# A change to a kernel

A Trainium2 kernel in raw Bass. Each change is traced through the code before it is run; then its result is given, and at the end why.

## The inputs

From the reference program:

~~~python
kernel_name = 'mk_prb_d1_jaxref_r8_9b9305'
~~~

The reference program's inputs, by name, type and shape:

~~~text
L0_attn_X: float32 [2, 1024, 256]
L0_attn_W_in: float32 [768, 256]
L0_attn_b_in: float32 [768]
L0_attn_W_out: float32 [256, 256]
L0_attn_b_out: float32 [256]
L0_ffn_gate_w: float32 [64, 256]
L0_ffn_gate_up_proj: float32 [64, 256, 192]
L0_ffn_down_proj: float32 [64, 96, 256]
L0_ffn_shared_gate_w: float32 [192, 256]
L0_ffn_shared_up_w: float32 [192, 256]
L0_ffn_shared_down_w: float32 [256, 192]
~~~

## The kernel

This version passes the check below. Parts that the changes do not touch are left out, as marked.

~~~python
from contextlib import ExitStack
import concourse.bass as bass
from concourse import mybir
F32 = mybir.dt.float32
F32R = mybir.dt.float32r
U32 = mybir.dt.uint32
I32 = mybir.dt.int32
ALU = mybir.AluOpType
ACT = mybir.ActivationFunctionType
AX_X = mybir.AxisListType.X
P = 128
D = 256
KD = D // P
T = 2048
NT = T // P
NG = 4
TG = NT // NG
GT = TG * P
SEQ_TILES = NT // 2
ROT = D // 2
E = 64
TOPK = 6
CAP = 64
I = 96
SI = 2 * I
NP = E // 2
NW = 3
ROW = D + E
SUMROWS = T + CAP
QKV = 3 * D
SH0 = QKV
WCOLS = SH0 + 2 * SI
EPS = 1e-5
LOWEST = -87.3
PADDED = 1.0
CHOSEN = 2.0
EARLY_T = 11
POOL_T = 6
SLOTS_T = 7
WARM_UP = 44
SCALE_AT = (4, 8)
PART = 2
B_CHUNK = (0, 1)
B_CHUNK6 = (0, 1, 4, 5, 6, 7)
B_LOGITS = (2, 3)
B_SLOTS = 3
B_GXT = 0
B_H = 1
B_EO = (2, 3)
B_QK = (4, 5)
B_V = 6
B_A = 7
B_SH = (4, 5, 6)
B_SHD = 7
B_QT = (4, 5)
B_OUT = (6, 7)
FILL = [[] for _ in range(NP)]
for _t in range(EARLY_T, NT):
    FILL[_t - EARLY_T] += [("qkv", _t)]
_at = NT - EARLY_T
FILL[_at + SCALE_AT[0]] += [("scale", 0)]
FILL[_at + SCALE_AT[1]] += [("scale", 1)]
for _g in range(NG):
    for _b in range(3):
        FILL[_at + 4 * _g + _b] += [("up", _g, _b)]
    FILL[_at + 4 * _g + 3] += [("hid", _g)]
    FILL[_at + 4 * _g + 4] += [("split", _g)]
    _i = _at + 4 * _g + (6 if _g < NG - 1 else 5)
    FILL[_i] += [("down", 2 * _g)]
    FILL[_i + 1] += [("down", 2 * _g + 1)]
_at += 4 * NG + 2
for _t in range(NT):
    FILL[_t] += [("rotq", _t)]
    FILL[_at + _t * (NP - _at) // NT] += [("qt", _t)]
def build(nc, X, W_in, b_in, W_out, b_out, gate_w, gate_up, down, sh_gate, sh_up, sh_down,
          cos_t, sin_t, out, rows, sums):
    x_d = X.rearrange("b s d -> (b s) d").rearrange("(n p) d -> p n d", p=P)
    out_d = out.rearrange("b s d -> (b s) d").rearrange("(n p) d -> p n d", p=P)
    rows_d = rows.rearrange("(n p) c -> p n c", p=P)
    order = [("norm", 0), ("gate", 0), ("x", 0), ("x", 1), ("norm", 1), ("x", 2), ("x", 3), ("logits", 0)]
    order += [("resid", 0), ("resid", 1), ("norm", 2), ("w", 0), ("x", 4), ("x", 5), ("w", 1), ("resid", 2), ("logits", 1), ("x", 6), ("x", 7)]
    order += [("bias", 0), ("exp", 0), ("logits", 2), ("w", 2), ("resid", 3), ("exp", 1), ("logits", 3), ("exp", 2)]
    order += [("qkv", 0), ("key", 0), ("key", 1), ("exp", 3), ("w", 3), ("w", 4), ("qkv", 1), ("sd", 0), ("wo", 0)]
    order += [("qkv", t) for t in range(2, SLOTS_T)] + [("slots", 0)] + [("qkv", t) for t in range(SLOTS_T, EARLY_T - 1)]
    chunks = [c for c in order if c[0] in ("gate", "x", "w", "key", "sd", "wo")]
    number = {c: n for n, c in enumerate(chunks)}
    before_qkv = [c for c in order[:order.index(("qkv", 0))] if c in number]
    bank_of = {c: B_CHUNK6[n % 6] if c in before_qkv else B_CHUNK[n % 2] for n, c in enumerate(chunks)}
    freed = {c: max([m + 1 for m, d in enumerate(chunks[:n]) if bank_of[d] == bank_of[c]], default=0)
             for n, c in enumerate(chunks)}
    def lows(n):
        return sum(c[0] in ("gate", "x") for c in chunks[:n])
    with ExitStack() as ctx:
        def sb(name, shape, dt=F32):
            return ctx.enter_context(nc.sbuf_tensor(name, shape, dt))
        def sem(name):
            return ctx.enter_context(nc.semaphore(name))
        x = sb("x", [P, NT, D])
        scores = sb("scores", [P, NT, E])
        xT_hi = sb("xT_hi", [P, KD, T], F32R)
        xT_lo = sb("xT_lo", [P, KD, T], F32R)
        w_raw = sb("w_raw", [P, 12, D])
        sd_raw = sb("sd_raw", [P, KD, SI])
        wT_hi = sb("wT_hi", [P, KD, WCOLS], F32R)
        wT_lo = sb("wT_lo", [P, KD, WCOLS], F32R)
        gateT = sb("gateT", [P, KD, 2 * E], F32R)
        lg = sb("lg", [P, 2, TG, E])
        woT = sb("woT", [P, KD, D])
        woA = sb("woA", [P, 2, KD, D])
        woA_hi = sb("woA_hi", [P, 2, KD, D], F32R)
        woA_lo = sb("woA_lo", [P, 2, KD, D], F32R)
        sdT_hi = sb("sdT_hi", [P, 2, D], F32R)
        sdT_lo = sb("sdT_lo", [P, 2, D], F32R)
        ident = sb("ident", [P, P])
        ones = sb("ones", [P, P], F32R)
        bias_hl = sb("bias_hl", [P, QKV + D], F32R)
        cos = sb("cos", [P, SEQ_TILES, ROT])
        sin = sb("sin", [P, SEQ_TILES, ROT])
        stats = sb("stats", [P, NT, 6])
        mv = sb("mv", [P, NT, 2])
        var = sb("var", [P, NT])
        rstd = sb("rstd", [P, NT])
        nmr = sb("nmr", [P, NT])
        minus_half = sb("minus_half", [P, TG])
        kconst_i = sb("kconst_i", [P, NT], I32)
        kconst = sb("kconst", [P, NT])
        cpart_i = sb("cpart_i", [P, 1], I32)
        cpart = sb("cpart", [P, 1])
        base = sb("base", [P, 1])
        best = sb("best", [P, NT, 8])
        best_sh = sb("best_sh", [P, TG, 8])
        shifted = sb("shifted", [P, 2, TG, E + 2])
        marked = sb("marked", [P, TG, E + 2])
        expo = sb("expo", [P, 2, TG, E])
        esum = sb("esum", [P, NT])
        einv = sb("einv", [P, NT])
        cand = sb("cand", [P, CAP])
        other = sb("other", [E, CAP])
        slots = sb("slots", [E, 2, CAP])
        keyc = sb("keyc", [P, NP])
        tokf = sb("tokf", [P, NP])
        padc = sb("padc", [P, NP])
        from_row = sb("from_row", [P, NP], U32)
        to_row = sb("to_row", [P, NP], U32)
        q = sb("q", [P, NT, D])
        k = sb("k", [P, 3, D])
        v = sb("v", [P, 3, D])
        ksq = sb("ksq", [P, D])
        rot_q = sb("rot_q", [P, 2, ROT])
        rot_k = sb("rot_k", [P, 2, ROT])
        kv = sb("kv", [P, POOL_T, D])
        ss = sb("ss", [P, NT])
        ssm = sb("ssm", [P, NT])
        rnorm = sb("rnorm", [P, NT])
        acol = sb("acol", [P, 4])
        sh_sg = sb("sh_sg", [P, 2, GT])
        sh_hid = sb("sh_hid", [P, 2, GT])
        sh_hi = sb("sh_hi", [P, 2, GT], F32R)
        sh_lo = sb("sh_lo", [P, GT], F32R)
        sh_hi1 = sb("sh_hi1", [P, GT], F32R)
        qT_hi = sb("qT_hi", [P, 2, KD, P], F32R)
        qT_lo = sb("qT_lo", [P, 2, KD, P], F32R)
        gu = sb("gu", [P, NW, 2, KD, 2 * I])
        dn = sb("dn", [I, NW, 2, D])
        gx = sb("gx", [P, 4, ROW])
        gxT = sb("gxT", [P, 2, KD, P])
        sg = sb("sg", [P, I])
        hid = sb("hid", [P, I])
        hidT = sb("hidT", [I, P])
        wsl = sb("wsl", [P, 4])
        eo = sb("eo", [P, 4, D])
        spare = sb("spare", [P, 1])
        zeros = sb("zeros", [P, D])
        w_stage = sh_hid
        acc = lg[:, :, :, :].rearrange("p a t e -> p a (t e)")
        xn = q
        bias = gx[:, :, :].rearrange("p r c -> p (r c)")[:, 0:QKV + D]
        key = woA[:, :, :, :].rearrange("p s k d -> p (s k d)").rearrange("p (j h e) -> p j h e", h=2, e=E)
        keyT = eo[:, :, :].rearrange("p r d -> p (r d)")
        ps = ctx.enter_context(nc.psum_tensor("ps", [P, 8, 512], F32))
        x_in = [sem(f"x_in{g}") for g in range(NG)]
        gate_in = sem("gate_in")
        win_in = sem("win_in")
        wout_in = sem("wout_in")
        sh_in = sem("sh_in")
        sd_in = sem("sd_in")
        table_in = sem("table_in")
        bias_in = sem("bias_in")
        ident_ok = sem("ident_ok")
        iota_ok = sem("iota_ok")
        vconst_ok = sem("vconst_ok")
        vstep = sem("vstep")
        gstep = sem("gstep")
        var_ok = sem("var_ok")
        rstd_ok = sem("rstd_ok")
        nmr_ok = sem("nmr_ok")
        xn_ok = sem("xn_ok")
        resid_ok = sem("resid_ok")
        chunk_ok = sem("chunk_ok")
        hi_ok = sem("hi_ok")
        lo_ok = sem("lo_ok")
        wlo_ok = sem("wlo_ok")
        logits_ok = sem("logits_ok")
        lg_ok = sem("lg_ok")
        shifted_ok = sem("shifted_ok")
        exp_ok = sem("exp_ok")
        einv_ok = sem("einv_ok")
        marked_ok = sem("marked_ok")
        scores_ok = sem("scores_ok")
        xn_out = [sem(f"xn_out{g}") for g in range(NG)]
        scores_out = sem("scores_out")
        zero_out = sem("zero_out")
        bias_hi_ok = sem("bias_hi_ok")
        bias_ok = sem("bias_ok")
        sdb_ok = sem("sdb_ok")
        qkv_ok = sem("qkv_ok")
        qkv_copied = sem("qkv_copied")
        v_copied = sem("v_copied")
        qrot_ok = sem("qrot_ok")
        kv_ok = sem("kv_ok")
        rnorm_ok = sem("rnorm_ok")
        a_ok = sem("a_ok")
        aT_ok = sem("aT_ok")
        acol_ok = sem("acol_ok")
        woa_ok = sem("woa_ok")
        slots_ok = sem("slots_ok")
        slotsT_ok = sem("slotsT_ok")
        index_ok = sem("index_ok")
        shup_ok = sem("shup_ok")
        silu_ok = sem("silu_ok")
        shid_ok = sem("shid_ok")
        shhi_ok = sem("shhi_ok")
        shlo_ok = sem("shlo_ok")
        shd_ok = sem("shd_ok")
        shadd_ok = sem("shadd_ok")
        qt_ok = sem("qt_ok")
        qhi_ok = sem("qhi_ok")
        qlo_ok = sem("qlo_ok")
        dense_ok = sem("dense_ok")
        dadd_ok = sem("dadd_ok")
        gu_in = [sem(f"gu_in{r}") for r in range(NW)]
        dn_in = [sem(f"dn_in{r}") for r in range(NW)]
        gx_in = [sem(f"gx_in{r}") for r in range(4)]
        gtr_ok = sem("gtr_ok")
        gxT_ok = sem("gxT_ok")
        up_ok = sem("up_ok")
        sg_ok = sem("sg_ok")
        hid_ok = sem("hid_ok")
        ht_ok = sem("ht_ok")
        hidT_ok = sem("hidT_ok")
        wsl_ok = sem("wsl_ok")
        down_ok = sem("down_ok")
        eo_ok = sem("eo_ok")
        scattered = sem("scattered")
        sum_in = [sem(f"sum_in{g}") for g in range(NT // PART)]
        half_sum = sem("half_sum")
        total_ok = sem("total_ok")
        out_done = sem("out_done")
        block = ctx.enter_context(nc.Block())
        def tiles(g):
            return range(TG * g, TG * g + TG)
        def logits(t):
            j = t % TG
            return ps[:, B_LOGITS[t // TG % 2], 2 * E * j:2 * E * j + 2 * E]
        def w_cols(n):
            return slice(2 * P * n, min(2 * P * n + 2 * P, WCOLS))
        def rotate(eng, done, a, tmp, c, s):
            pairs = a[:, 0:ROT].rearrange("p (h two) -> p h two", two=2)
            done(eng.tensor_tensor(tmp[:, 0, :], a[:, 0:ROT], c, ALU.mult))
            done(eng.tensor_tensor(tmp[:, 1, :].rearrange("p (h two) -> p h two", two=2), pairs[:, :, ::-1],
                                   s.rearrange("p (h two) -> p h two", two=2), ALU.mult))
            return eng.tensor_tensor(a[:, 0:ROT], tmp[:, 0, :], tmp[:, 1, :], ALU.add)
        def tables(t):
            return cos[:, t % SEQ_TILES, :], sin[:, t % SEQ_TILES, :]
        def rotate_k(eng, done, t):
            eng.wait_ge(qkv_copied, t + 1)
            done(rotate(eng, done, k[:, t % 3, :], rot_k, *tables(t)))
            if t >= POOL_T:
                eng.wait_ge(a_ok, t - POOL_T + 1)
            eng.tensor_tensor(kv[:, t % POOL_T, :], k[:, t % 3, :], v[:, t % 3, :], ALU.mult).then_inc(kv_ok, 1)
        @block.sync
        def _(sp):
            sp.dma_start(w_raw[0:E, 11, :], gate_w).then_inc(gate_in, 16)
            for g in range(NG):
# ... lines 285 to 290 left out
            def weights(i):
                if i >= NW:
                    sp.wait_ge(up_ok, i - NW + 1)
                for e in range(2):
                    sp.dma_start(gu[:, i % NW, e, :, :],
                                 gate_up[2 * i + e].rearrange("(p k) n -> p k n", k=KD)).then_inc(gu_in[i % NW], 16)
                if i >= NW:
                    sp.wait_ge(down_ok, i - NW + 1)
                sp.dma_start(dn[:, i % NW, :, :], down[2 * i:2 * i + 2].rearrange("e i d -> i e d")).then_inc(dn_in[i % NW], 16)
# ... lines 300 to 340 left out
        def _(pool):
            steps = [0]
            def done(ins):
                steps[0] += 1
                ins.then_inc(gstep, 1)
                pool.wait_ge(gstep, steps[0])
# ... lines 347 to 357 left out
            def rstds(g):
                pool.wait_ge(var_ok, g + 1)
                s = slice(TG * g, TG * g + TG)
                pool.tensor_tensor(rstd[:, s], var[:, s], minus_half[:, :], ALU.pow).then_inc(rstd_ok, 1)
            def residual(g):
                pool.wait_ge(xn_ok, TG * g + TG)
                s = slice(TG * g, TG * g + TG)
                pool.tensor_tensor(x[:, s, :], x[:, s, :], xn[:, s, :], ALU.add).then_inc(resid_ok, 1)
            def group_scores(g):
                pool.wait_ge(exp_ok, TG * g + TG)
                pool.wait_ge(einv_ok, g + 1)
                s = slice(TG * g, TG * g + TG)
                pool.tensor_tensor(scores[:, s, :], expo[:, g % 2, :, :],
                                   einv[:, s].unsqueeze(2).to_broadcast([P, TG, E]), ALU.mult).then_inc(scores_ok, 1)
# ... lines 372 to 384 left out
            def inverse_norms(t, n):
                pool.wait_ge(qkv_copied, t + n)
                done(pool.tensor_scalar(ssm[:, t:t + n], ss[:, t:t + n], 1e-24, None, ALU.max))
                pool.tensor_tensor(rnorm[:, t:t + n], ssm[:, t:t + n], minus_half[:, 0:1].to_broadcast([P, n]),
                                   ALU.pow).then_inc(rnorm_ok, n)
            n_low = n_scores = n_resid = 0
            for g in range(NG):
                rstds(g)
            for c in order:
                if c[0] == "resid":
                    residual(c[1])
                    n_resid += 1
                elif c[0] == "exp":
                    group_scores(c[1])
                    n_scores += 1
                elif c[0] in ("w", "sd"):
                    weight_low(n_low, c)
                    n_low += 1
                elif c[0] == "bias":
# ... lines 404 to 411 left out
                    pool.wait_ge(bias_ok, 1)
                elif c[0] == "qkv":
                    if c[1] == 0:
                        pool.wait_ge(table_in, 32)
# ... lines 416 to 419 left out
            def gather(i):
                if i >= 4:
                    pool.wait_ge(gtr_ok, i - 3)
                    pool.wait_ge(wsl_ok, 2 * (i - 3))
                pool.indirect_dma_start(gx[:, i % 4, :], None, rows[:, :],
                                        bass.IndirectOffsetOnAxis(ap=from_row[:, i:i + 1], axis=0),
                                        bounds_check=T - 1, oob_is_err=False).then_inc(gx_in[i % 4], 16)
# ... lines 427 to 430 left out
            for i in range(4):
                gather(i)
            for t in range(POOL_T, EARLY_T, 2):
                inverse_norms(t, min(2, EARLY_T - t))
            gather(4)
            gather(5)
            pool.wait_ge(zero_out, 48)
            for i in range(NP):
                if i + 6 < NP:
                    gather(i + 6)
                for f in FILL[i - 1] if i else []:
                    if f[0] == "qkv":
                        inverse_norms(f[1], 1)
                pool.wait_ge(eo_ok, i + 1)
# ... lines 445 to 451 left out
        def _(act):
# ... lines 453 to 466 left out
            n_low = 0
            for c in order:
                if c[0] in ("gate", "x", "w", "key", "sd", "wo"):
                    n = number[c]
                    bank = ps[:, bank_of[c], :]
# ... lines 472 to 492 left out
                elif c[0] == "bias":
                    act.wait_ge(bias_in, 64)
                    act.wait_ge(vconst_ok, 5)
                    act.activation(bias_hl[0:33, :], bias[0:33, :], ACT.Copy).then_inc(bias_hi_ok, 1)
                elif c[0] == "sd":
                    act.wait_ge(wlo_ok, n_low - 1)
                    b2 = bank.rearrange("p (k m) -> p k m", k=2)
# ... lines 500 to 511 left out
                    act.activation(spare[:, :], ident[:, 0:1], ACT.Silu)
                elif c[0] == "wo":
                    act.activation(woT[:, :, :], bank.rearrange("p (k m) -> p k m", k=KD), ACT.Copy).then_inc(hi_ok, 1)
                elif c[0] == "key":
                    act.activation(keyT[:, 4 * P * c[1]:4 * P * c[1] + 4 * P], bank, ACT.Copy).then_inc(hi_ok, 1)
                elif c[0] == "exp":
                    g = c[1]
                    if g >= 2:
                        act.wait_ge(scores_ok, g - 1)
                    for j in range(TG):
                        t = TG * g + j
                        act.wait_ge(shifted_ok, t + 1)
                        act.activation(expo[:, g % 2, j, :], shifted[:, g % 2, j, 0:E], ACT.Exp,
                                       accum_out=esum[:, t:t + 1]).then_inc(exp_ok, 1)
                elif c[0] == "qkv":
                    qkv_copy(c[1])
            def gxT_copy(i):
                act.wait_ge(gtr_ok, i + 1)
                if i >= 2:
                    act.wait_ge(up_ok, i - 1)
                act.activation(gxT[:, i % 2, :, :], ps[:, B_GXT, 0:D].rearrange("p (k c) -> p k c", k=KD),
                               ACT.Copy).then_inc(gxT_ok, 1)
            def silu(i):
                act.wait_ge(up_ok, i + 1)
                if i:
                    act.wait_ge(hid_ok, i)
                act.activation(sg[:, :], ps[:, B_H, 0:I], ACT.Silu).then_inc(sg_ok, 1)
            def q_high(t):
                act.wait_ge(qt_ok, t + 1)
                if t >= 2:
                    act.wait_ge(dense_ok, t - 1)
                act.activation(qT_hi[:, t % 2, :, :], ps[:, B_QT[t % 2], 0:D].rearrange("p (k c) -> p k c", k=KD),
                               ACT.Copy).then_inc(qhi_ok, 1)
            gxT_copy(0)
            qkv_copy(EARLY_T - 1)
            silu(0)
            gxT_copy(1)
            for i in range(NP):
# ... lines 550 to 554 left out
                act.activation(hidT[:, :], ps[0:I, B_GXT, D:D + P], ACT.Copy).then_inc(hidT_ok, 1)
                qts = [f[1] for f in FILL[i] if f[0] == "qt"]
                for t in qts[:1]:
                    q_high(t)
                if i + 1 < NP:
                    silu(i + 1)
                for f in FILL[i]:
                    if f[0] == "qkv":
                        qkv_copy(f[1])
                    elif f[0] == "hid":
# ... lines 565 to 570 left out
                    elif f[0] == "split":
# ... lines 572 to 578 left out
                        act.activation(sh_hi[0:SI - P, 1, :], sh_hid[0:SI - P, 1, :], ACT.Copy).then_inc(shhi_ok, 1)
                for t in qts[1:]:
                    q_high(t)
            for n in range(NT // PART):
# ... lines 583 to 585 left out
        def passes(hi_a, lo_a, hi_b, lo_b):
            return ((hi_a, hi_b), (hi_a, lo_b), (lo_a, hi_b))
        @block.tensor
        def _(pe):
# ... lines 590 to 612 left out
            pe.wait_ge(gate_in, 16)
            for c in order:
                if c[0] in ("gate", "x", "w", "key", "sd", "wo"):
                    n = number[c]
                    bank = ps[:, bank_of[c], :]
# ... lines 618 to 630 left out
                elif c[0] == "w":
# ... lines 632 to 638 left out
                    tr.then_inc(chunk_ok, 1)
                elif c[0] == "sd":
                    pe.wait_ge(sd_in, 16)
                    for b in range(2):
                        pe.transpose(bank[:, P * b:P * b + P], sd_raw[:, b, 0:P], ident[:, :])
                        tr = pe.transpose(bank[0:SI - P, D + P * b:D + P * b + P], sd_raw[:, b, P:SI], ident[:, :])
                    tr.then_inc(chunk_ok, 1)
                elif c[0] == "wo":
                    pe.wait_ge(wout_in, 16)
                    for kd in range(KD):
# ... lines 649 to 651 left out
                    tr.then_inc(chunk_ok, 1)
                elif c[0] == "key":
                    pe.wait_ge(marked_ok, NG)
                    for j in range(4):
                        tr = pe.transpose(bank[:, P * j:P * j + P],
                                          key[:, 4 * c[1] + j, :, :].rearrange("p h e -> p (h e)"), ident[:, :])
                    tr.then_inc(chunk_ok, 1)
                elif c[0] == "logits":
# ... lines 660 to 670 left out
                    mm.then_inc(logits_ok, 1)
                elif c[0] == "qkv":
                    project(c[1])
                elif c[0] == "slots":
                    pe.wait_ge(slots_ok, 1)
                    pe.transpose(ps[:, B_SLOTS, 0:E], slots[:, :, :].rearrange("e two c -> e (two c)"),
                                 ident[0:E, 0:E]).then_inc(slotsT_ok, 1)
            def gx_transposes(i):
                pe.wait_ge(gx_in[i % 4], 16 * (i // 4 + 1))
                if i:
                    pe.wait_ge(gxT_ok, i)
                if i >= 3:
                    pe.wait_ge(hidT_ok, i - 2)
                for kd in range(KD):
                    tr = pe.transpose(ps[:, B_GXT, 0:D][:, P * kd:P * kd + P], gx[:, i % 4, kd:D:KD], ident[:, :])
                tr.then_inc(gtr_ok, 1)
            def shared_up(g, b):
                if b == 0 and g == 0:
                    pe.wait_ge(qkv_copied, NT)
                elif b == 0:
                    pe.wait_ge(shid_ok, 2 * g)
                cols = slice(SH0 + P * b, SH0 + P * b + P)
                mms = [(w[:, kd, cols], xx[:, kd, GT * g:GT * g + GT])
                       for kd in range(KD) for w, xx in passes(wT_hi, wT_lo, xT_hi, xT_lo)]
                for m, (a, r) in enumerate(mms):
                    mm = pe.matmul(ps[:, B_SH[b], :], a, r, start=(m == 0), stop=(m == len(mms) - 1))
                mm.then_inc(shup_ok, 1)
# ... lines 698 to 716 left out
            def q_transposes(t):
                pe.wait_ge(qrot_ok, t + 1)
                pe.wait_ge(shid_ok, 2 * NG)
                if t >= 2:
                    pe.wait_ge(qhi_ok, t - 1)
                    pe.wait_ge(qlo_ok, t - 1)
                for kd in range(KD):
                    tr = pe.transpose(ps[:, B_QT[t % 2], 0:D][:, P * kd:P * kd + P], q[:, t, P * kd:P * kd + P], ident[:, :])
                tr.then_inc(qt_ok, 1)
# ... lines 726 to 740 left out
            def up(i):
                pe.wait_ge(gxT_ok, i + 1)
                pe.wait_ge(gu_in[i % NW], 32 * (i // NW + 1))
                if i:
                    pe.wait_ge(hid_ok, i)
                for kd in range(KD):
                    for e in range(2):
                        mm = pe.matmul(ps[CAP * e:CAP * e + CAP, B_H, 0:2 * I], gxT[:, i % 2, kd, CAP * e:CAP * e + CAP],
                                       gu[:, i % NW, e, kd, :], start=(kd == 0), stop=(kd == KD - 1))
                mm.then_inc(up_ok, 1)
            gx_transposes(0)
            project(EARLY_T - 1)
            up(0)
            gx_transposes(1)
            for i in range(NP):
                if i + 2 < NP:
                    gx_transposes(i + 2)
                qts = [f[1] for f in FILL[i] if f[0] == "qt"]
                for t in qts[:1]:
                    q_transposes(t)
                pe.wait_ge(hid_ok, i + 1)
                pe.transpose(ps[0:I, B_GXT, D:D + P], hid[:, :], ident[:, :]).then_inc(ht_ok, 1)
                if i + 1 < NP:
                    up(i + 1)
                for f in FILL[i]:
                    if f[0] == "qkv":
                        project(f[1])
                    elif f == ("scale", 0):
# ... lines 769 to 775 left out
                    elif f[0] == "down":
                        shared_down(f[1])
                for t in qts[1:]:
                    q_transposes(t)
                for t in qts:
                    if t:
                        dense(t - 1)
# ... lines 783 to 786 left out
                if i >= 2:
                    pe.wait_ge(eo_ok, i - 1)
                for e in range(2):
                    mm = pe.matmul(ps[CAP * e:CAP * e + CAP, B_EO[i % 2], 0:D], hidT[:, CAP * e:CAP * e + CAP],
                                   dn[:, i % NW, e, :], start=True, stop=True)
                mm.then_inc(down_ok, 1)
        @block.vector
        def _(dve):
            steps = [0]
            def step(ins):
                steps[0] += 1
                ins.then_inc(vstep, 1)
                return steps[0]
            def done(ins):
                dve.wait_ge(vstep, step(ins))
            def layer_stats(g):
                dve.wait_ge(x_in[g], 16)
                for t in tiles(g):
                    n = step(dve.bn_stats(stats[:, t, :], x[:, t, :]))
                dve.wait_ge(vstep, n)
                for t in tiles(g):
                    n = step(dve.bn_aggr(mv[:, t, :], stats[:, t, :]))
                dve.wait_ge(vstep, n)
                dve.tensor_scalar(var[:, TG * g:TG * g + TG], mv[:, TG * g:TG * g + TG, 1], EPS, None,
                                  ALU.add).then_inc(var_ok, 1)
            def minus_mean(g):
                s = slice(TG * g, TG * g + TG)
                dve.wait_ge(rstd_ok, g + 1)
                dve.scalar_tensor_tensor(out=nmr[:, s], in0=mv[:, s, 0], scalar=-1.0, in1=rstd[:, s],
                                         op0=ALU.mult, op1=ALU.mult).then_inc(nmr_ok, 1)
            def normalise(g):
                dve.wait_ge(rstd_ok, g + 1)
                dve.wait_ge(xn_ok, TG * g)
                for t in tiles(g):
                    dve.tensor_scalar(xn[:, t, :], x[:, t, :], mv[:, t, 0:1], rstd[:, t:t + 1],
                                      ALU.subtract, ALU.mult).then_inc(xn_ok, 1)
            def low_part(c):
                n = number[c]
                bank = ps[:, bank_of[c], :]
                dve.wait_ge(hi_ok, n + 1)
                if c[0] == "gate":
                    dve.tensor_tensor(gateT[:, :, E:2 * E], bank[:, 0:KD * E].rearrange("p (k e) -> p k e", k=KD),
                                      gateT[:, :, 0:E].bitcast(F32), ALU.subtract).then_inc(lo_ok, 1)
                else:
                    g, kd = c[1] // 2, c[1] % 2
                    s = slice(GT * g, GT * g + GT)
                    dve.tensor_tensor(xT_lo[:, kd, s], bank, xT_hi[:, kd, s].bitcast(F32), ALU.subtract).then_inc(lo_ok, 1)
            def choose(g):
                dve.wait_ge(logits_ok, g + 1)
                if g >= 2:
                    dve.wait_ge(shifted_ok, TG * (g - 1))
                halves = ps[:, B_LOGITS[g % 2], :].rearrange("p (t h e) -> p t h e", h=2, e=E)
                done(dve.tensor_copy(lg[:, g % 2, :, :], halves[:, :, 0, :]))
                dve.tensor_tensor(lg[:, g % 2, :, :], lg[:, g % 2, :, :], halves[:, :, 1, :], ALU.add).then_inc(lg_ok, 1)
                dve.wait_ge(lg_ok, g + 1)
                for j, t in enumerate(tiles(g)):
                    n = step(dve.max(best[:, t, :], lg[:, g % 2, j, :]))
                dve.wait_ge(vstep, n)
                if g >= 2:
                    dve.wait_ge(exp_ok, TG * (g - 1))
                for j, t in enumerate(tiles(g)):
                    dve.tensor_scalar(shifted[:, g % 2, j, 0:E], lg[:, g % 2, j, :], best[:, t, 0:1], LOWEST,
                                      ALU.subtract, ALU.max).then_inc(shifted_ok, 1)
                s = slice(TG * g, TG * g + TG)
                done(dve.tensor_tensor(best_sh[:, :, 0:TOPK], best[:, s, 0:TOPK],
                                       best[:, s, 0:1].to_broadcast([P, TG, TOPK]), ALU.subtract))
                done(dve.tensor_scalar(best_sh[:, :, 0:TOPK], best_sh[:, :, 0:TOPK], LOWEST, None, ALU.max))
                dve.wait_ge(shifted_ok, TG * g + TG)
                for j in range(TG):
                    n = step(dve.match_replace(marked[:, j, :], best_sh[:, j, :], shifted[:, g % 2, j, :], CHOSEN))
                dve.wait_ge(vstep, n)
                j0 = TG * g % SEQ_TILES
                dve.scalar_tensor_tensor(out=key[:, j0:j0 + TG, g // 2, :], in0=marked[:, :, 0:E], scalar=CHOSEN,
                                         in1=kconst[:, s].unsqueeze(2).to_broadcast([P, TG, E]),
                                         op0=ALU.is_equal, op1=ALU.mult).then_inc(marked_ok, 1)
            def invert_sums(g):
                s = slice(TG * g, TG * g + TG)
                dve.wait_ge(exp_ok, TG * g + TG)
                dve.reciprocal(einv[:, s], esum[:, s]).then_inc(einv_ok, 1)
            dve.memset(zeros[:, :], 0.0).then_inc(vconst_ok, 1)
            dve.memset(bias[0:33, :], 0.0).then_inc(vconst_ok, 1)
            n = step(dve.memset(shifted[:, :, :, E:E + 2], PADDED))
            n = step(dve.memset(best_sh[:, :, TOPK:8], PADDED))
            dve.memset(bias_hl[:, :].bitcast(F32), 0.0).then_inc(vconst_ok, 1)
            n = step(dve.memset(ones[:, :].bitcast(F32), 1.0))
            dve.memset(sdT_lo[SI - P:P, 1, :].bitcast(F32), 0.0).then_inc(vconst_ok, 1)
            dve.memset(sh_hi1[SI - P:P, :].bitcast(F32), 1.0).then_inc(vconst_ok, 1)
            dve.wait_ge(iota_ok, 1)
            n = step(dve.tensor_copy(kconst[:, :], kconst_i[:, :]))
            n = step(dve.tensor_copy(cpart[:, :], cpart_i[:, :]))
            dve.wait_ge(vstep, n)
            layer_stats(0)
            layer_stats(1)
            minus_mean(0)
            layer_stats(2)
            minus_mean(1)
            low_part(("gate", 0))
            low_part(("x", 0))
            low_part(("x", 1))
            layer_stats(3)
            minus_mean(2)
            low_part(("x", 2))
            low_part(("x", 3))
            normalise(3)
            choose(0)
            low_part(("x", 4))
            low_part(("x", 5))
            choose(1)
            low_part(("x", 6))
            low_part(("x", 7))
            invert_sums(0)
            choose(2)
            invert_sums(1)
            choose(3)
            invert_sums(2)
            dve.wait_ge(hi_ok, number[("key", 1)] + 1)
            for r in range(CAP // 8):
                done(dve.max(cand[:, 8 * r:8 * r + 8], keyT[:, :]))
                if r + 1 < CAP // 8:
                    done(dve.match_replace(keyT[:, :], cand[:, 8 * r:8 * r + 8], keyT[:, :], -1.0))
                if r == 0:
                    invert_sums(3)
            done(dve.tensor_copy(other[:, :], cand[E:2 * E, ::-1]))
            for copy in range(2):
                n = step(dve.tensor_tensor(slots[:, copy, :], cand[0:E, :], other[:, :], ALU.max))
            dve.wait_ge(vstep, n)
            dve.sem_inc(slots_ok, 1)
            dve.wait_ge(slotsT_ok, 1)
            slotsT = ps[:, B_SLOTS, 0:E].rearrange("c (i two) -> c i two", two=2)
            n = step(dve.tensor_copy(keyc[0:CAP, :], slotsT[0:CAP, :, 0]))
            done(dve.tensor_copy(keyc[CAP:P, :], slotsT[CAP:P, :, 1]))
            n = step(dve.tensor_scalar(tokf[:, :], keyc[:, :], -1.0, float(T), ALU.mult, ALU.add))
            done(dve.tensor_scalar(padc[:, :], keyc[:, :], 0.0, cpart[:, :], ALU.is_equal, ALU.mult))
            n = step(dve.tensor_scalar(from_row[:, :], tokf[:, :], float(T - 1), None, ALU.min))
            done(dve.scalar_tensor_tensor(out=to_row[:, :], in0=padc[:, :], scalar=base[:, :], in1=keyc[:, :],
                                          op0=ALU.add, op1=ALU.subtract))
            dve.sem_inc(index_ok, 1)
            def scale_wout(s):
                if s == 0:
                    dve.wait_ge(aT_ok, 1)
                    dve.wait_ge(hi_ok, number[("wo", 0)] + 1)
                    dve.tensor_copy(acol[:, :], ps[:, B_A, 0:4]).then_inc(acol_ok, 1)
                    dve.wait_ge(acol_ok, 1)
                for kd in range(KD):
                    a = acol[:, 2 * s + kd:2 * s + kd + 1]
                    n = step(dve.tensor_scalar(woA[:, s, kd, :], woT[:, kd, :], a, None, ALU.mult))
                dve.wait_ge(vstep, n)
                done(dve.tensor_copy(woA_hi[:, s, :, :], woA[:, s, :, :]))
                dve.tensor_tensor(woA_lo[:, s, :, :], woA[:, s, :, :], woA_hi[:, s, :, :].bitcast(F32),
                                  ALU.subtract).then_inc(woa_ok, 1)
            dve.wait_ge(table_in, 32)
            dve.wait_ge(kv_ok, POOL_T)
            def accumulate(t):
                s = t // SEQ_TILES
                dve.wait_ge(kv_ok, t + 1)
                dve.wait_ge(rnorm_ok, t + 1)
                if t:
                    dve.wait_ge(a_ok, t)
                if t % SEQ_TILES == 0:
                    dve.tensor_scalar(acc[:, s, :], kv[:, t % POOL_T, :], rnorm[:, t:t + 1], None, ALU.mult).then_inc(a_ok, 1)
                else:
                    dve.scalar_tensor_tensor(out=acc[:, s, :], in0=kv[:, t % POOL_T, :], scalar=rnorm[:, t:t + 1],
                                             in1=acc[:, s, :], op0=ALU.mult, op1=ALU.add).then_inc(a_ok, 1)
            for t in range(POOL_T):
                accumulate(t)
            for t in range(POOL_T, EARLY_T - 1):
                rotate_k(dve, done, t)
                if t - POOL_T >= 2:
                    accumulate(t - 2)
            def take_scores(i):
                dve.wait_ge(gx_in[i % 4], 16 * (i // 4 + 1))
                if i >= 4:
                    dve.wait_ge(hid_ok, i - 3)
                for e in range(2):
                    s = slice(CAP * e, CAP * e + CAP)
                    dve.tensor_copy(wsl[s, i % 4:i % 4 + 1], gx[s, i % 4, D + 2 * i + e:D + 2 * i + e + 1]).then_inc(wsl_ok, 1)
            def hidden(i):
                dve.wait_ge(sg_ok, i + 1)
                dve.wait_ge(wsl_ok, 2 * i + 2)
                if i:
                    dve.wait_ge(ht_ok, i)
                dve.scalar_tensor_tensor(out=hid[:, :], in0=sg[:, :], scalar=wsl[:, i % 4:i % 4 + 1],
                                         in1=ps[:, B_H, I:2 * I], op0=ALU.mult, op1=ALU.mult).then_inc(hid_ok, 1)
            def output(i):
                dve.wait_ge(down_ok, i + 1)
                if i >= 4:
                    dve.wait_ge(scattered, 16 * (i - 3))
                dve.tensor_copy(eo[:, i % 4, :], ps[:, B_EO[i % 2], 0:D]).then_inc(eo_ok, 1)
            def q_low(t):
                dve.wait_ge(qhi_ok, t + 1)
                if t >= 2:
                    dve.wait_ge(dense_ok, t - 1)
                dve.tensor_tensor(qT_lo[:, t % 2, :, :], ps[:, B_QT[t % 2], 0:D].rearrange("p (k c) -> p k c", k=KD),
                                  qT_hi[:, t % 2, :, :].bitcast(F32), ALU.subtract).then_inc(qlo_ok, 1)
            def add_dense(t):
                dve.wait_ge(dense_ok, t + 1)
                dve.wait_ge(shadd_ok, NT // 2)
                dve.tensor_tensor(x[:, t, :], ps[:, B_OUT[t % 2], 0:D], x[:, t, :], ALU.add).then_inc(dadd_ok, 1)
            take_scores(0)
            take_scores(1)
            rotate_k(dve, done, EARLY_T - 1)
            hidden(0)
            for t in range(EARLY_T - 3, EARLY_T):
                accumulate(t)
            for i in range(NP):
                if i:
                    output(i - 1)
                for f in FILL[i - 2] if i >= 2 else []:
                    if f[0] == "qkv":
                        accumulate(f[1])
                for f in FILL[i - 1] if i else []:
                    if f[0] == "qkv":
                        rotate_k(dve, done, f[1])
                    elif f[0] == "down":
                        t2 = f[1]
                        xx = x[:, 2 * t2:2 * t2 + 2, :]
                        dve.wait_ge(shd_ok, t2 + 1)
                        dve.wait_ge(resid_ok, NG)
                        dve.tensor_tensor(xx, ps[:, B_SHD, :].rearrange("p (n d) -> p n d", n=2), xx,
                                          ALU.add).then_inc(shadd_ok, 1)
                if i + 2 < NP:
                    take_scores(i + 2)
                qts = [f[1] for f in FILL[i] if f[0] == "qt"]
                for t in qts[:1]:
                    q_low(t)
                if i + 1 < NP:
                    hidden(i + 1)
                for f in FILL[i]:
                    if f[0] == "scale":
                        scale_wout(f[1])
                    elif f[0] == "rotq":
                        t = f[1]
                        dve.wait_ge(qkv_copied, t + 1)
                        if t:
                            dve.wait_ge(qrot_ok, t)
                        rotate(dve, done, q[:, t, :], rot_q, *tables(t)).then_inc(qrot_ok, 1)
                    elif f[0] == "hid":
                        g = f[1]
                        dve.wait_ge(silu_ok, 2 * g + 1)
                        if g:
                            dve.wait_ge(shhi_ok, 2 * g)
                            dve.wait_ge(shlo_ok, 2 * g)
                        dve.tensor_tensor(sh_hid[:, 0, :], sh_sg[:, 0, :], ps[:, B_SH[2], :], ALU.mult).then_inc(shid_ok, 1)
                        dve.wait_ge(silu_ok, 2 * g + 2)
                        dve.tensor_tensor(sh_hid[0:SI - P, 1, :], sh_sg[0:SI - P, 1, :], ps[SI - P:P, B_SH[1], :],
                                          ALU.mult).then_inc(shid_ok, 1)
                    elif f[0] == "split":
                        g = f[1]
                        dve.wait_ge(shhi_ok, 2 * g + 1)
                        if g:
                            dve.wait_ge(shd_ok, 2 * g)
                        dve.tensor_tensor(sh_lo[:, :], sh_hid[:, 0, :], sh_hi[:, 0, :].bitcast(F32),
                                          ALU.subtract).then_inc(shlo_ok, 1)
                        dve.wait_ge(shhi_ok, 2 * g + 2)
                        dve.tensor_tensor(sh_hi[SI - P:P, 1, :], sh_hid[0:SI - P, 1, :],
                                          sh_hi[0:SI - P, 1, :].bitcast(F32), ALU.subtract).then_inc(shlo_ok, 1)
                for t in qts:
                    if t > qts[0]:
                        q_low(t)
                    if t >= 2:
                        add_dense(t - 2)
            add_dense(NT - 2)
            output(NP - 1)
            add_dense(NT - 1)
            dve.wait_ge(dadd_ok, NT)
            for n in range(NT // PART):
                s = slice(PART * n, PART * n + PART)
                dve.wait_ge(sum_in[n], 32)
                dve.tensor_tensor(x[:, s, :], x[:, s, :], q[:, s, :], ALU.add).then_inc(half_sum, 1)
                dve.wait_ge(half_sum, n + 1)
                dve.tensor_tensor(x[:, s, :], x[:, s, :], w_raw[:, PART * (n % 4):PART * (n % 4) + PART, :],
                                  ALU.add).then_inc(total_ok, 1)
_INS = ['L0_attn_X', 'L0_attn_W_in', 'L0_attn_b_in', 'L0_attn_W_out', 'L0_attn_b_out', 'L0_ffn_gate_w',
        'L0_ffn_gate_up_proj', 'L0_ffn_down_proj', 'L0_ffn_shared_gate_w', 'L0_ffn_shared_up_w',
        'L0_ffn_shared_down_w']
_OUTS = [((2, 1024, 256), 'float32')]
def rope_tables(seq, rot):
    import numpy as _np
    inv = (1.0 / _np.float32(10000.0) ** (_np.arange(0, rot, 2, dtype=_np.float32) / _np.float32(rot))).astype(_np.float32)
    angle = _np.repeat(_np.arange(seq, dtype=_np.float32)[:, None] * inv[None, :], 2, axis=-1)
    sign = _np.where(_np.arange(rot) % 2 == 0, _np.float32(-1), _np.float32(1))
    return _np.cos(angle).astype(_np.float32), (_np.sin(angle) * sign).astype(_np.float32)
def kernel(**inputs):
    import numpy as _np
    import concourse.bacc as _bacc
    from concourse import mybir as _mybir
    from concourse.bass_utils import run_bass_kernel_spmd as _run
    nc = _bacc.Bacc("TRN2", target_bir_lowering=False, num_devices=1)
    arrays, args = {}, []
    named = [(name, _np.ascontiguousarray(inputs[name])) for name in _INS]
    named += list(zip(("cos_table", "sin_table"), rope_tables(1024, 128)))
    for name, a in named:
        arrays[f"in_{name}_dram"] = a
        args.append(nc.dram_tensor(f"in_{name}_dram", a.shape, _mybir.dt.from_np(a.dtype), kind="ExternalInput").ap())
    for i, (shape, dtype) in enumerate(_OUTS):
        dt = _mybir.dt.from_np(_np.dtype(dtype))
        args.append(nc.dram_tensor(f"out_{i}_dram", shape, dt, kind="ExternalOutput").ap())
    rows = nc.dram_tensor("token_rows", (T, ROW), _mybir.dt.float32, kind="Internal").ap()
    sums = nc.dram_tensor("expert_sums", (2 * SUMROWS, D), _mybir.dt.float32, kind="Internal").ap()
    build(nc, *args, rows, sums)
    r = _run(nc, [arrays], core_ids=[0])
    return r.results[0]["out_0_dram"]
~~~

## The check

Each version is built for the chip and then run in the instruction-level simulator with its race detector on. The run must end, and the outputs must be finite and agree with the reference within bounds. A version can fail by a data race, a semaphore race, a deadlock, NaN or inf, wrong values, a read of memory that it has not written, or a refusal by the build. The simulator fills memory that was never written with NaN and refuses most reads of bytes that still belong to an earlier tile.

## Change 1, to the kernel above

~~~diff
--- before.py
+++ after.py
@@ -36,7 +36,7 @@
 CHOSEN = 2.0
 EARLY_T = 11
 POOL_T = 6
-SLOTS_T = 7
+SLOTS_T = 8
 WARM_UP = 44
 SCALE_AT = (4, 8)
 PART = 2
@@ -80,8 +80,9 @@
     order = [("norm", 0), ("gate", 0), ("x", 0), ("x", 1), ("norm", 1), ("x", 2), ("x", 3), ("logits", 0)]
     order += [("resid", 0), ("resid", 1), ("norm", 2), ("w", 0), ("x", 4), ("x", 5), ("w", 1), ("resid", 2), ("logits", 1), ("x", 6), ("x", 7)]
     order += [("bias", 0), ("exp", 0), ("logits", 2), ("w", 2), ("resid", 3), ("exp", 1), ("logits", 3), ("exp", 2)]
-    order += [("qkv", 0), ("key", 0), ("key", 1), ("exp", 3), ("w", 3), ("w", 4), ("qkv", 1), ("sd", 0), ("wo", 0)]
-    order += [("qkv", t) for t in range(2, SLOTS_T)] + [("slots", 0)] + [("qkv", t) for t in range(SLOTS_T, EARLY_T - 1)]
+    order += [("qkv", 0), ("key", 0), ("key", 1), ("exp", 3), ("qkv", 1), ("qkv", 2), ("w", 3), ("qkv", 3), ("w", 4)]
+    order += [("qkv", 4), ("sd", 0), ("qkv", 5), ("wo", 0)]
+    order += [("qkv", t) for t in range(6, SLOTS_T)] + [("slots", 0)] + [("qkv", t) for t in range(SLOTS_T, EARLY_T - 1)]
     chunks = [c for c in order if c[0] in ("gate", "x", "w", "key", "sd", "wo")]
     number = {c: n for n, c in enumerate(chunks)}
     before_qkv = [c for c in order[:order.index(("qkv", 0))] if c in number]
@@ -984,13 +985,18 @@
                 dve.tensor_tensor(x[:, t, :], ps[:, B_OUT[t % 2], 0:D], x[:, t, :], ALU.add).then_inc(dadd_ok, 1)
             take_scores(0)
             take_scores(1)
+            accumulate(EARLY_T - 3)
+            hidden(0)
             rotate_k(dve, done, EARLY_T - 1)
-            hidden(0)
-            for t in range(EARLY_T - 3, EARLY_T):
-                accumulate(t)
+            accumulate(EARLY_T - 2)
+            accumulate(EARLY_T - 1)
             for i in range(NP):
                 if i:
                     output(i - 1)
+                qts = [f[1] for f in FILL[i] if f[0] == "qt"]
+                for t in qts[:1]:
+                    if t >= 2:
+                        add_dense(t - 2)
                 for f in FILL[i - 2] if i >= 2 else []:
                     if f[0] == "qkv":
                         accumulate(f[1])
@@ -1006,7 +1012,6 @@
                                           ALU.add).then_inc(shadd_ok, 1)
                 if i + 2 < NP:
                     take_scores(i + 2)
-                qts = [f[1] for f in FILL[i] if f[0] == "qt"]
                 for t in qts[:1]:
                     q_low(t)
                 if i + 1 < NP:
@@ -1040,9 +1045,8 @@
                         dve.wait_ge(shhi_ok, 2 * g + 2)
                         dve.tensor_tensor(sh_hi[SI - P:P, 1, :], sh_hid[0:SI - P, 1, :],
                                           sh_hi[0:SI - P, 1, :].bitcast(F32), ALU.subtract).then_inc(shlo_ok, 1)
-                for t in qts:
-                    if t > qts[0]:
-                        q_low(t)
+                for t in qts[1:]:
+                    q_low(t)
                     if t >= 2:
                         add_dense(t - 2)
             add_dense(NT - 2)
~~~

### Trace

1. The diff, in order.
 - `SLOTS_T` 7 → 8: PE's slots transpose (bank 3, `slots_ok`, `slotsT_ok`) moves behind `("qkv", 7)`.
 - `order`: w3, w4, sd and wo are spread between qkv 1 to 5. This touches banks 0/1 and 4 to 6, `chunk_ok`, `hi_ok`, `wlo_ok`, `w_stage`, `kv_ok` and `qkv_copied`.
 - DVE prologue: `accumulate(8)`, `hidden(0)`, `rotate_k(10)`, `accumulate(9)`, `accumulate(10)`. This touches `acc`, `kv`, `hid`, `a_ok`, `hid_ok` and `kv_ok`.
 - DVE loop: `add_dense(t - 2)` for the first qt of an iteration moves up to just behind `output(i - 1)`. This touches banks 6/7, `x`, `dense_ok`, `shadd_ok` and `dadd_ok`.
 - `qts` is computed earlier, and the tail loop covers `qts[1:]` only.

2. Chunk numbering. Ahead of qkv 0 stand gate, x0 to x7, w0, w1 and w2: 12 chunks, n = 0 to 11. Afterwards key0 = 12, key1 = 13, w3 = 14, w4 = 15, sd = 16, wo = 17, in the same relative order as before. `number`, `bank_of` (bank 0 for even n, 1 for odd n) and `freed` are therefore unchanged.

3. Do the earlier projections need w3 or w4? `w_cols(n)` gives w2 columns 512 to 767 and w3 columns from 768, which is `SH0`. The q, k and v columns end at QKV = 768, so the data are ready with w2. The body of `project` is left out.

4. Does the interleaving block ACT against Pool? ACT's sd has `act.wait_ge(wlo_ok, n_low - 1)`. If n_low counts the five w chunks, that is 4, the low part of w3. Pool does w3 after qkv 2 and before qkv 3; its qkv 2 needs `qkv_copied` 3, which ACT gives before its own w3. ACT reaches sd after copying qkv 4. The printed waits form no cycle. `qkv_copy` and `weight_low` are left out, so their own waits are not judged.

5. Slots behind qkv 7. `k` has three slots. Copies up to t = 8 reuse slots freed by kv 0 to 5, which Pool makes because POOL_T = 6. DVE's first own `rotate_k(6)` comes after `slotsT_ok`, and only the slot of copy 9 depends on it. PE's project 7 precedes that need, so bank 3 and `slots_ok` show no cycle. DVE waits for `slotsT_ok` before reading bank 3.

6. DVE prologue. The preceding loop runs `rotate_k` 6 to 9 and `accumulate` 6 and 7, so `a_ok` is 8.
 - `accumulate(8)` needs `kv_ok` 9 (10 issued), `rnorm_ok` 9 and `a_ok` 8. Pool's `inverse_norms(8, 2)` waits `qkv_copied` 10, and ACT's copy 9 needs nothing later than kv 6.
 - `hidden(0)` needs `sg_ok` 1. ACT runs copy 10 and then `silu(0)`; PE runs project 10 and then `up(0)`. Neither needs kv 10, since copy 10 reuses slot 1, freed by kv 7.
 - `rotate_k(10)` writes kv slot 4 under `a_ok` 5, already met. `accumulate(9)` and `accumulate(10)` follow with `a_ok` 9 and 10. The order 8, 9, 10 is kept, and the `a_ok` wait closes the same-engine read of `acc`.

7. Where do the qts lie? The first `_at` is 16 − 11 = 5; the second is 5 + 16 + 2 = 23. `FILL[23 + t * 9 // 16]` gives FILL[23]: 0, 1; FILL[24]: 2, 3; FILL[25]: 4, 5; FILL[27]: 8; FILL[31]: 15. The first moved call with t >= 2 is at i = 24 with t = 2, that is `add_dense(0)`.

8. Is its matmul done by then? PE calls `dense(t - 1)` for t in FILL[23] = [0, 1], so `dense(0)` is issued in PE iteration 23. The `q_low(0)` and `q_low(1)` calls are in DVE iteration 23. On the printed lines `dense_ok` 1 does not depend on DVE iteration 24.

9. `add_dense` has a second wait: `dve.wait_ge(shadd_ok, NT // 2)`, a value of 8. Who supplies it? The printed increment is DVE's own `.then_inc(shadd_ok, 1)`, in the branch for "down" of `for f in FILL[i - 1] if i else []`, once per f[1] = 0 to 7.
 - For g = 3, `_i = 5 + 12 + 5 = 22`: down 6 in FILL[22], down 7 in FILL[23].
 - For g = 2, `_i = 5 + 8 + 6 = 19`: down 4 in FILL[19], down 5 in FILL[20].
 - DVE thus adds down 6 at i = 23 and down 7 at i = 24.

10. DVE iteration 24 by hand. `output(23)` runs first. Then qts = [2, 3], t = 2, and `add_dense(0)` waits for `shadd_ok` >= 8. Seven increments (down 0 to 6) have been issued. The eighth stands further down the same iteration, behind this wait on the same in-order queue. In the old text the call stood at the end of iteration 24, after the FILL[23] loop, so the count was 8 there.

11. Could the eighth increment come from elsewhere? The sum of bank 7 into `x` is DVE's work and its eight items account exactly for NT // 2 = 8. ACT's and PE's printed lines never raise `shadd_ok`, and GpSimd cannot read PSUM, as the Trainium skill's page "PSUM — Partial Sum Buffer" states. DVE therefore blocks itself. PE and ACT then run dry: PE's `hid_ok` wait for the next step is never met, because `hidden(25)` lies behind the same wait.

12. Later placements. At i = 25 `add_dense(2)` would find `shadd_ok` at 8. The tail loop `for t in qts[1:]` still covers t = 3, 5, 7, 10, 12, 14, and the first entries cover 2, 4, 6, 8, 9, 11, 13, 15. Each of `add_dense(0)` to `(13)` is called once, with 14 and 15 after the loop. The count is complete, so the sole defect here is the position at i = 24.

13. Weighing. The order change and the prologue show no fault on the printed lines. The moved `add_dense(0)` waits for an increment that its own engine issues later, on every schedule and independent of timing. The forecast is a deadlock at DVE iteration 24.

Verdict before the run: it deadlocks (chance of passing: 2 in 100).

### Result

The version deadlocked.

~~~text
DeadlockException: Deadlock detected!
simulate(): machine quiescent with 19 timeline(s) still parked — deadlock:
  Core 0: DVE waits for an instruction of its own.
  Core 0: DVE is stuck at I-3784 (TensorTensor, kernel.py:985): shadd_ok (Sem160) is 7 and must be >= 8. DVE I-3787 (TensorTensor, kernel.py:1011) would add 1, but comes 2 instructions after this wait, on the same engine.
  Core 0: PL is stuck at I-691 (RegisterMove, just before kernel.py:425): wsl_ok (Sem183) is 52 and must be >= 54. DVE I-3790 (TensorCopy, kernel.py:963) would add 1, but comes 4 instructions after I-378
~~~

## Trying a fix

Steps 9 to 11 found this fault. The message's `shadd_ok` 7 against 8 is DVE's moved `add_dense(0)`; the named DVE I-3787 is the down 7 sum behind it. Pool's `wsl_ok` 52 against 54 follows, before the cut. A repair puts the moved call behind that sum.

~~~diff
--- before.py
+++ after.py
@@ -995,7 +995,4 @@
                     output(i - 1)
                 qts = [f[1] for f in FILL[i] if f[0] == "qt"]
-                for t in qts[:1]:
-                    if t >= 2:
-                        add_dense(t - 2)
                 for f in FILL[i - 2] if i >= 2 else []:
                     if f[0] == "qkv":
@@ -1011,4 +1008,7 @@
                         dve.tensor_tensor(xx, ps[:, B_SHD, :].rearrange("p (n d) -> p n d", n=2), xx,
                                           ALU.add).then_inc(shadd_ok, 1)
+                for t in qts[:1]:
+                    if t >= 2:
+                        add_dense(t - 2)
                 if i + 2 < NP:
                     take_scores(i + 2)
~~~

At i = 24 the eighth `shadd_ok` increment now precedes `add_dense(0)`, which still stands ahead of `take_scores`, `q_low` and `hidden`. For each first qt, `dense(t - 2)` is issued in an earlier PE iteration, so `dense_ok` should arrive. The 16 calls keep their order and count. The remaining risk is a wait in the left-out body of `dense`, or a race that the stop at iteration 24 hid; both look unlikely. Chance of passing: 93 in 100.

The patched version passed the check.

The run confirms that no wait in the patched order deadlocks and that the outputs agree; the patched version was not run on a chip. The patch cures the fault. It gives up the early place only at i = 24: from i = 25 both "qkv" and "down" loops ahead of the call are empty. The left-out body of `dense`, named as a risk, raised no fault in the simulator. The printed lines show no other place to mend.

## Why change 1 failed

A wait holds back everything later in its own engine's stream, so an increment from that engine has to stand ahead of the wait that counts it. The rule comes from the code and from the message, which places the increment "on the same engine". Before the change `add_dense` stood at the end of the iteration, behind the down loop.

A chip would be harmed too (not run). The Trainium skill's page "Debugging Trainium Hangs" names unsatisfiable semaphore waits as a cause of hangs, and "PSUM — Partial Sum Buffer" calls VectorE's queue strict FIFO.

The trace in hindsight. The forecast was right. Step 10 decided it, and steps 7, 9 and 12 recount correctly.

Step 1 spreads all four chunks between qkv 1 and qkv 5, but the new `order` has wo behind qkv 5, ahead of qkv 6. The forecast does not rest on it.

Step 2's "bank 0 for even n, 1 for odd n" is the rule for chunks 12 to 17 only. The first 12 use `B_CHUNK6[n % 6]`, so n = 2 has bank 4. Its conclusion that nothing changed stands.

Step 4 guessed the value of `n_low` and what Pool waits for in its qkv branch, since those lines are left out; that Pool takes w3 between qkv 2 and qkv 3 follows from the printed `order`. Steps 3, 5 and 6 also lean on unprinted parts of `project` and the copies. The patched version keeps the new chunk order, `SLOTS_T = 8` and the new prologue, so the simulator raised no objection to them. That says nothing about the chip.

To carry over. When a call with a semaphore wait moves earlier inside a loop, count the increments that its own engine has issued by that exact point in the first iteration where the call runs.
